# A change to a kernel

A Trainium2 kernel in Tile for eight cores. Each change is traced through the code before it is run; then its result is given, and at the end why.

## The inputs

From the reference program:

~~~python
kernel_name = 'mk_xattn_seq_d2_seqx_r8_c1c2a3'
~~~

The reference program's inputs, by name, type and shape, before any split over the cores:

~~~text
x: bfloat16 [128, 64, 160]
ctx_2048: bfloat16 [128, 64, 256]
L0_xattn_Wq: bfloat16 [160, 160]
L0_xattn_Wk: bfloat16 [160, 256]
L0_xattn_Wv: bfloat16 [160, 256]
L0_xattn_Wk_ip: bfloat16 [160, 256]
L0_xattn_Wv_ip: bfloat16 [160, 256]
L0_xattn_Wo: bfloat16 [160, 160]
L0_xattn_bo: bfloat16 [160]
L1_xattn_a1_wq: bfloat16 [160, 1280]
L1_xattn_a1_wk: bfloat16 [160, 1280]
L1_xattn_a1_wv: bfloat16 [160, 1280]
L1_xattn_a1_wo: bfloat16 [1280, 160]
L1_xattn_a1_bo: bfloat16 [160]
L1_xattn_a2_wq: bfloat16 [160, 1280]
L1_xattn_a2_wk: bfloat16 [256, 1280]
L1_xattn_a2_wv: bfloat16 [256, 1280]
L1_xattn_a2_wo: bfloat16 [1280, 160]
L1_xattn_a2_bo: bfloat16 [160]
L1_xattn_ff_w1: bfloat16 [160, 1280]
L1_xattn_ff_b1: bfloat16 [1280]
L1_xattn_ff_w2: bfloat16 [640, 160]
L1_xattn_ff_b2: bfloat16 [160]
L1_xattn_ln1_g: bfloat16 [160]
L1_xattn_ln1_b: bfloat16 [160]
L1_xattn_ln2_g: bfloat16 [160]
L1_xattn_ln2_b: bfloat16 [160]
L1_xattn_ln3_g: bfloat16 [160]
L1_xattn_ln3_b: bfloat16 [160]
~~~

## The kernel

This version passes the check below.

~~~python
import ml_dtypes
import numpy as np
from concourse import bass, mybir
BF = mybir.dt.bfloat16
F32 = mybir.dt.float32
I32 = mybir.dt.int32
AF = mybir.ActivationFunctionType
ALU = mybir.AluOpType
NT = 8
G = 2
TPG = NT // G
GT = TPG * 128
SHIFT = (30.0, 40.0, 50.0)
ZLO, ZHI = 1e-32, 1e35
TINY = 2.0**-126
NGOOD = 1024
VH = ((0, 8), (8, 16), (16, 20))
def input_shard_spec():
    return {
        "x": (("core_a", "core_b", "hbm"), None, None),
        "ctx_2048": (("core_a", "core_b", "hbm"), None, None),
    }
def kernel(tc, ins, outs):
    nc = tc.nc
    out = outs[0]
    W = {k.replace("L1_xattn_", ""): v for k, v in ins.items()}
    pools = [
        tc.tile_pool(name="const", bufs=1),
        tc.tile_pool(name="work", bufs=2),
        tc.tile_pool(name="small", bufs=4),
        tc.tile_pool(name="vp", bufs=3),
        tc.tile_pool(name="qk", bufs=5),
        tc.tile_pool(name="t2k", bufs=7),
        tc.tile_pool(name="psum", bufs=8, space=bass.MemoryType.PSUM),
    ]
    const, work, small, vp, qk, t2k, psum = [p.__enter__() for p in pools]
    load = {"act": 0.0, "dve": 0.0}
    def ps_f32():
        return psum.tile([128, 512], F32, tag="ps", name="ps")
    def ps_bf():
        return psum.tile([128, 1024], BF, tag="ps", name="ps")
    def ca(n):
        load["act"] += n * 0.833 + 60
    def cd(n, r=1.0):
        load["dve"] += n * 1.042 / r + 68
    def evac(o, i, n, bf=False):
        a = load["act"] + n * 0.833 + 60
        d = load["dve"] + n * 1.042 / (2 if bf else 1) + 68
        if a <= d:
            nc.scalar.copy(o, i)
            load["act"] = a
        else:
            nc.vector.tensor_copy(out=o, in_=i)
            load["dve"] = d
    ident_d = nc.inline_tensor(np.eye(128, dtype=ml_dtypes.bfloat16), name="ident_c")
    mk = np.zeros((128, 22), np.float32)
    for p in range(128):
        mk[p, (p % 32) // 8] = 1.0
        mk[p, 6 + p // 8] = 1.0
        for v in range(2):
            mk[p, 4 + v] = float((p % 32) // 8 == 2 * ((p // 32) % 2) + v)
    mask_d = nc.inline_tensor(mk, name="mask_c")
    nc.scalar.preload_act_table_set("natural_log_exp_and_others")
    ident = const.tile([128, 128], BF, name="ident")
    mask = const.tile([128, 22], F32, name="mask")
    xf = W["x"][:].rearrange("b s c -> (b s) c").rearrange("(p t) c -> t p c", t=128)
    cf = W["ctx_2048"][:].rearrange("b s c -> (b s) c").rearrange("(p t) c -> t p c", t=128)
    w0 = {}
    cin = [t2k.tile([128, TPG, 256], BF, name="cin", tag="t2k") for g in range(G)]
    xin = [const.tile([128, TPG, 160], BF, name=f"xin{g}") for g in range(G)]
    for nm, kk in (("Wk", 256), ("Wq", 160), ("Wv", 256), ("Wo", 160)):
        w0[nm] = work.tile([128, 2, 256], BF, name="raw" + nm, tag="gt", bufs=4)
    nc.sync.dma_start(out=ident[:], in_=ident_d[:])
    nc.sync.dma_start(out=cin[0][:], in_=cf[:, 0:TPG])
    for nm in ("Wk", "Wq", "Wv", "Wo"):
        nc.scalar.dma_start(out=w0[nm][0:80, :, 0 : W["L0_xattn_" + nm].shape[1]], in_=W["L0_xattn_" + nm][:].rearrange("(k p) c -> p k c", p=80))
    nc.sync.dma_start(out=xin[0][:], in_=xf[:, 0:TPG])
    nc.sync.dma_start(out=mask[:], in_=mask_d[:])
    nc.sync.dma_start(out=cin[1][:], in_=cf[:, TPG:NT])
    nc.sync.dma_start(out=xin[1][:], in_=xf[:, TPG:NT])
    vec = const.tile([16, 256], BF, name="vec")
    nc.vector.memset(vec[:].bitcast(F32), 0.0)
    def bcast_row(nm):
        t = const.tile([128, 160], BF, name="bc_" + nm)
        nc.gpsimd.dma_start(t[:], W[nm][:].unsqueeze(0).broadcast_to([128, 160]))
        return t
    b_o0 = bcast_row("L0_xattn_bo")
    def load_w160(nm, n):
        t = const.tile([128, n], BF, name="w_" + nm)
        nc.sync.dma_start(out=t[:], in_=W[nm][0:128, :])
        if nm == "a1_wv":
            u = const.tile([128, 512], BF, name="wt_" + nm)
            for r, (h0, h1) in enumerate(VH):
                nc.sync.dma_start(out=u[32 * r : 32 * r + 32, 0 : (h1 - h0) * 64], in_=W[nm][128:160, h0 * 64 : h1 * 64])
            return t, u
        u = const.tile([128, 3, 128], BF, name="wt_" + nm)
        for r in range(4):
            nc.sync.dma_start(out=u[32 * r : 32 * r + 32, 0 : (13 - r) // 4, :],
                              in_=W[nm][128:160, :].rearrange("p (c n) -> p c n", n=128)[:, r:10:4, :])
        return t, u
    def load_w256(nm, n):
        t = const.tile([128, 2, n], BF, name="w_" + nm)
        nc.sync.dma_start(out=t[:], in_=W[nm][:].rearrange("(k p) n -> p k n", p=128))
        return t
    def load_wo(nm):
        t = const.tile([128, 10, 160], BF, name="w_" + nm)
        nc.sync.dma_start(out=t[:], in_=W[nm][:].rearrange("(k p) n -> p k n", p=128))
        return t
    for i, nm in enumerate(("ln1_g", "ln1_b", "ln2_g", "ln2_b", "ln3_g", "ln3_b")):
        nc.gpsimd.dma_start(vec[i : i + 1, 0:160], W[nm][:].unsqueeze(0))
        nc.gpsimd.dma_start(
            vec[i : i + 1, 160:256].rearrange("o (r c) -> o r c", r=3),
            W[nm][128:160].unsqueeze(0).unsqueeze(0).broadcast_to([1, 3, 32]),
        )
    nc.gpsimd.dma_start(vec[6:16, 0:128], W["ff_b1"][:].rearrange("(r c) -> r c", r=10))
    wk2 = load_w256("a2_wk", 1280)
    wv2 = load_w256("a2_wv", 1280)
    wq1 = load_w160("a1_wq", 1280)
    wk1 = load_w160("a1_wk", 1280)
    wv1 = load_w160("a1_wv", 1280)
    b_a1 = bcast_row("a1_bo")
    b_a2 = bcast_row("a2_bo")
    b_f2 = bcast_row("ff_b2")
    wo1 = load_wo("a1_wo")
    wq2 = load_w160("a2_wq", 1280)
    wo2 = load_wo("a2_wo")
    wf1 = load_w160("ff_w1", 1280)
    wf2 = const.tile([128, 5, 160], BF, name="wf2")
    nc.sync.dma_start(out=wf2[:], in_=W["ff_w2"][:].rearrange("(k p) n -> p k n", p=128))
    v0blk = const.tile([128, NT * 2, 10, 18], BF, name="v0blk")
    nc.vector.memset(v0blk[:].bitcast(F32), 0.0)
    nc.vector.memset(v0blk[0:64, :, :, 8:9], 1.0)
    nc.vector.memset(v0blk[64:128, :, :, 17:18], 1.0)
    NPT = 6
    ptb = [const.tile([128, 8, 128], BF, name=f"ptb{i}") for i in range(NPT)]
    for t in ptb:
        nc.gpsimd.memset(t[:], TINY)
    ptn = [0]
    vcol = const.tile([128, 32], F32, name="vcol")
    def wT(nm, nk):
        t = const.tile([128, nk, 256], BF, name="T" + nm)
        raw = w0[nm]
        width = W["L0_xattn_" + nm].shape[1]
        ps = ps_bf()
        for k in range(nk):
            kw = min(128, width - 128 * k)
            for b in range(2):
                nc.tensor.transpose(ps[0:kw, k * 256 + 80 * b : k * 256 + 80 * b + 80], raw[0:80, b, 128 * k : 128 * k + kw], ident[0:80, 0:80])
        for k in range(nk):
            kw = min(128, width - 128 * k)
            if kw < 128:
                nc.vector.memset(t[:, k, :].bitcast(F32), 0.0)
            nc.vector.tensor_copy(out=t[0:kw, k, 0:160], in_=ps[0:kw, k * 256 : k * 256 + 160])
            nc.vector.tensor_copy(
                out=t[0:kw, k, 160:256].rearrange("p (r c) -> p r c", r=3),
                in_=ps[0:kw, k * 256 + 128 : k * 256 + 160].unsqueeze(1).broadcast_to([kw, 3, 32]),
            )
        return t
    xres = const.tile([128, NT, 160], F32, name="xres")
    good = const.tile([128, 6], F32, name="good")
    gtot = const.tile([128, 1], F32, name="gtot")
    gsum = const.tile([128, 2], BF, name="gsum")
    evf = const.tile([128, 8, 2], BF, name="evf")
    ones = const.tile([128, 1], F32, name="ones")
    nc.gpsimd.memset(ones[:], 1.0)
    rzall = const.tile([128, 3, NT, 20], F32, name="rzall")
    y = xin
    perm = const.tile([128, 2, 192], BF, name="perm")
    nc.gpsimd.memset(perm[:].bitcast(F32), 0.0)
    for sh in range(2):
        nc.gpsimd.tensor_copy(out=perm[:, sh, 64:128], in_=ident[:, sh:128:2])
    ctxT = [const.tile([128, 2, GT], BF, name=f"ctxT{g}") for g in range(G)]
    T0 = {}
    st = [dict() for _ in range(G)]
    def ln_a(g, li, bias, pr, newton=False):
        d = st[g]
        if pr == 0:
            d[("nh", li)] = t2k.tile([128, TPG, 256], BF, name="nh", tag="t2k")
            if li == 3:
                d["xb"] = t2k.tile([128, TPG, 256], BF, name="xb", tag="t2k")
        nh = d[("nh", li)]
        mv = small.tile([128, 2, 2], F32, name="mv")
        for k in range(2):
            sx = small.tile([128, 6], F32, name="st")
            nc.vector.bn_stats(out=sx[:], in_=xres[:, g * TPG + 2 * pr + k, :])
            nc.vector.bn_aggr(out=mv[:, k, :], in_=sx[:])
            cd(160)
            cd(10)
        rstd = small.tile([128, 2], F32, name="rstd")
        if newton:
            ve = small.tile([128, 2], F32, name="ve")
            ta = small.tile([128, 2], F32, name="ta")
            nc.vector.tensor_scalar(out=ve[:], in0=mv[:, :, 1], scalar1=1e-5, scalar2=None, op0=ALU.add)
            nc.vector.tensor_scalar(out=ta[:].bitcast(I32), in0=ve[:].bitcast(I32), scalar1=1, scalar2=None, op0=ALU.logical_shift_right)
            nc.vector.tensor_scalar(out=rstd[:].bitcast(I32), in0=ta[:].bitcast(I32), scalar1=-1, scalar2=0x5F3759DF, op0=ALU.mult, op1=ALU.add)
            for _ in range(3):
                nc.vector.tensor_tensor(out=ta[:], in0=rstd[:], in1=rstd[:], op=ALU.mult)
                nc.vector.scalar_tensor_tensor(out=ta[:], in0=ta[:], scalar=-0.5, in1=ve[:], op0=ALU.mult, op1=ALU.mult)
                nc.vector.scalar_tensor_tensor(out=rstd[:], in0=ta[:], scalar=1.5, in1=rstd[:], op0=ALU.add, op1=ALU.mult)
            cd(700)
        else:
            lnv = small.tile([128, 2], F32, name="lnv")
            nc.scalar.activation(lnv[:], mv[:, :, 1], AF.Ln, bias=1e-5)
            nc.scalar.activation(rstd[:], lnv[:], AF.Exp, scale=-0.5)
            ca(200)
        for k in range(2):
            i = 2 * pr + k
            xt = xres[:, g * TPG + i, :]
            kw = dict(scalar1=mv[:, k, 0:1], scalar2=rstd[:, k : k + 1], op0=ALU.subtract, op1=ALU.mult)
            nc.vector.tensor_scalar(out=nh[:, i, 0:128], in0=xt[:, 0:128], **kw)
            nc.vector.tensor_scalar(out=nh[:, i, 128:256].rearrange("p (r c) -> p r c", r=4),
                                    in0=xt[:, 128:160].unsqueeze(1).broadcast_to([128, 4, 32]), **kw)
            cd(250)
            cd(60)
        for k in range(2):
            p = g * TPG + 2 * pr + k
            nc.gpsimd.tensor_tensor(out=d["xb"][:, 2 * pr + k, 0:160] if li == 3 else xres[:, p, :], in0=xres[:, p, :], in1=bias[:], op=ALU.add)
    def ln_b(g, li, t0=0, t1=TPG):
        nh = st[g][("nh", li)]
        ps = [ps_bf(), ps_bf()]
        n = (t1 - t0) * 128
        for k in range(2):
            for i in range(t0, t1):
                o = (i - t0) * 128
                nc.tensor.transpose(ps[k][:, o : o + 128], nh[:, i, 128 * k : 128 * k + 128], ident[:])
        if t0 == 0:
            st[g]["nT"] = [work.tile([128, GT], BF, name=f"nT{k}", bufs=3) for k in range(2)]
        nT = st[g]["nT"]
        c = 2 * (li - 1)
        ts = slice(128 * t0, 128 * t1)
        nc.vector.tensor_scalar(out=nT[0][:, ts], in0=ps[0][:, 0:n], scalar1=vcol[:, c : c + 1], scalar2=vcol[:, c + 1 : c + 2],
                                op0=ALU.mult, op1=ALU.add)
        nc.scalar.activation(nT[1][:, ts], ps[1][:, 0:n], AF.Identity, scale=vcol[:, 16 + c : 17 + c], bias=vcol[:, 17 + c : 18 + c])
        cd(n, 2)
        ca(n + 200)
    def unit160(items):
        banks = [ps_f32() for _ in items]
        for b, (lhs, rhs, lt, rt, w) in enumerate(items):
            nc.tensor.matmul(banks[b][:, 0:w], lt, rt, start=True, stop=False)
        for b, (lhs, rhs, lt, rt, w) in enumerate(items):
            nc.tensor.matmul(banks[b][:, 0:w], lhs, rhs, start=False, stop=True)
        return banks
    def tail_item(g, wt, c, ts=slice(0, GT)):
        w, u = wt
        nT = st[g]["nT"]
        r = slice(32 * (c % 4), 32 * (c % 4) + 32)
        return (w[:, c * 128 : c * 128 + 128], nT[0][:, ts], u[r, c // 4, :], nT[1][r, ts], ts.stop - ts.start)
    def projT_unit(g, chunks):
        chunks = sorted(chunks, key=lambda z: z[2] % 4)
        banks = unit160([tail_item(g, wt, c) for _, wt, c in chunks])
        for (dst, _, c), ps in zip(chunks, banks):
            evac(dst[:, c, :], ps[:], 512)
    def projV_unit(g, V, wv, i):
        nT = st[g]["nT"]
        w, u = wv
        ts = slice(128 * i, 128 * i + 128)
        items = []
        for r, (h0, h1) in enumerate(VH):
            n = (h1 - h0) * 64
            rs = slice(32 * r, 32 * r + 32)
            items.append((nT[0][:, ts], w[:, h0 * 64 : h1 * 64], nT[1][rs, ts], u[rs, 0:n], n))
        for (h0, h1), ps in zip(VH, unit160(items)):
            evac_v(V, i, h0, h1, ps)
    def evac_v(V, i, h0, h1, ps):
        n = (h1 - h0) * 64
        evac(V[:, i, h0:h1, 0:64], ps[:, 0:n].rearrange("p (h d) -> p h d", d=64), n)
    def new_v():
        V = vp.tile([128, TPG, 20, 65], BF, name="V", tag="V")
        nc.gpsimd.memset(V[:, :, :, 64:65], 1.0)
        return V
    def new_qk():
        return qk.tile([128, 10, GT], BF, name="QK", tag="qk")
    def seg_qkv1(g):
        d = st[g]
        def first():
            d["Q"], d["K"], d["V"] = new_qk(), new_qk(), new_v()
        units = [[("Q", c) for c in range(0, 4)], [("K", c) for c in range(0, 4)], [("Q", c) for c in range(4, 8)],
                 [("K", c) for c in range(4, 8)], [("Q", 8), ("Q", 9), ("K", 8), ("K", 9)]]
        segs = []
        for u, cs in enumerate(units):
            def f(u=u, cs=cs):
                if u == 0:
                    first()
                if u == 4:
                    for n in ("Q", "K"):
                        projT_unit(g, [(d[n], wq1 if n == "Q" else wk1, c) for n2, c in cs if n2 == n])
                else:
                    projT_unit(g, [(d[n], wq1 if n == "Q" else wk1, c) for n, c in cs])
            segs.append(f)
        for i in range(TPG):
            segs.append(lambda i=i: projV_unit(g, d["V"], wv1, i))
        return segs
    def seg_q2(g):
        d = st[g]
        segs = []
        for cs in (range(0, 4), range(4, 8), range(8, 10)):
            def f(cs=cs):
                if cs[0] == 0:
                    d["Q2"] = new_qk()
                projT_unit(g, [(d["Q2"], wq2, c) for c in cs])
            segs.append(f)
        return segs
    def seg_kv2(g):
        d = st[g]
        segs = []
        for c in range(0, 10, 2):
            def f(c=c):
                if c == 0:
                    d["K2"], d["V2"] = new_qk(), new_v()
                for cc in (c, c + 1):
                    ps = ps_f32()
                    for k in range(2):
                        nc.tensor.matmul(ps[:], wk2[:, k, cc * 128 : cc * 128 + 128], ctxT[g][:, k, :], start=(k == 0), stop=(k == 1))
                    evac(d["K2"][:, cc, :], ps[:], 512)
            segs.append(f)
        for i in range(TPG):
            def f(i=i):
                for h0, h1 in VH:
                    ps = ps_f32()
                    n = (h1 - h0) * 64
                    for k in range(2):
                        nc.tensor.matmul(ps[:, 0:n], ctxT[g][:, k, 128 * i : 128 * i + 128], wv2[:, k, h0 * 64 : h1 * 64],
                                         start=(k == 0), stop=(k == 1))
                    evac_v(d["V2"], i, h0, h1, ps)
            segs.append(f)
        return segs
    def safe_softmax(scores, scale, v_of, dh, out_ap):
        H2 = [slice(0, 64), slice(64, 128)]
        for h4 in range(0, 20, 4):
            ps = ps_f32()
            for k in range(4):
                scores(ps[:, 128 * k : 128 * k + 128], h4 + k)
            v = ps[:].rearrange("p (h k) -> p h k", k=128)
            mx = small.tile([128, 4], F32, name="mx")
            sub = work.tile([128, 4, 64], F32, name="sub", tag="gt", bufs=4)
            P = work.tile([128, 4, 128], BF, name="P", tag="gt", bufs=4)
            nc.vector.memset(P[:].bitcast(F32), 0.0)
            for r in H2:
                nc.vector.tensor_reduce(out=mx[r, :], in_=v[r, :, r], axis=mybir.AxisListType.X, op=ALU.max)
                nc.vector.tensor_tensor(out=sub[r, :, :], in0=v[r, :, r], in1=mx[r, :].unsqueeze(2).broadcast_to([64, 4, 64]), op=ALU.subtract)
                nc.scalar.activation(P[r, :, r], sub[r, :, :], AF.Exp, scale=scale)
            pp = ps_bf()
            for k in range(4):
                nc.tensor.transpose(pp[:, 128 * k : 128 * k + 128], P[:, k, :], ident[:])
            PT = work.tile([128, 4, 128], BF, name="PTs", tag="gt", bufs=4)
            nc.vector.tensor_copy(out=PT[:].rearrange("p h q -> p (h q)"), in_=pp[:, 0:512])
            po = ps_f32()
            for k in range(4):
                nc.tensor.matmul(po[:, (dh + 1) * k : (dh + 1) * (k + 1)], PT[:, k, :], v_of(h4 + k), start=True, stop=True)
            pov = po[:, 0 : 4 * (dh + 1)].rearrange("p (h e) -> p h e", e=dh + 1)
            rz = small.tile([128, 4], F32, name="rzs")
            nc.vector.reciprocal(out=rz[:], in_=pov[:, :, dh])
            nc.vector.tensor_tensor(out=out_ap[:, h4 : h4 + 4, :], in0=pov[:, :, 0:dh], in1=rz[:].unsqueeze(2).broadcast_to([128, 4, dh]), op=ALU.mult)
    def safe_l0(g):
        d = st[g]
        p0 = g * TPG
        xr = t2k.tile([128, TPG, 256], BF, name="xr", tag="t2k")
        nc.sync.dma_start(out=xr[:, :, 0:160], in_=xf[:, p0 : p0 + TPG])
        for r in range(3):
            nc.vector.tensor_copy(out=xr[:, :, 160 + 32 * r : 192 + 32 * r], in_=xr[:, :, 128:160])
        nc.vector.tensor_tensor(out=xres[:, p0 : p0 + TPG, :], in0=xr[:, :, 0:160], in1=b_o0[:].unsqueeze(1).broadcast_to([128, TPG, 160]), op=ALU.add)
        ps = ps_bf()
        for k in range(2):
            for i in range(TPG):
                o = k * 512 + i * 128
                nc.tensor.transpose(ps[:, o : o + 128], xr[:, i, 128 * k : 128 * k + 128], ident[:])
        xT = t2k.tile([128, 2, GT], BF, name="xT", tag="t2k")
        nc.vector.tensor_copy(out=xT[:], in_=ps[:].rearrange("p (k t) -> p k t", k=2))
        qk0 = []
        for w, xin_t in ((T0["Wq"], xT), (T0["Wk"], ctxT[g])):
            dst = t2k.tile([128, 2, GT], BF, name="qk0", tag="t2k")
            for c in range(2):
                pq = ps_f32()
                for k in range(2):
                    nc.tensor.matmul(pq[:], w[:, k, c * 128 : c * 128 + 128], xin_t[:, k, :], start=(k == 0), stop=(k == 1))
                nc.vector.tensor_copy(out=dst[:, c, :], in_=pq[:])
            qk0.append(dst)
        q0, k0 = qk0
        d["on0"] = t2k.tile([128, TPG, 256], BF, name="on0", tag="t2k")
        nc.vector.memset(d["on0"][:, :, 160:256], 0.0)
        for i in range(TPG):
            cs = slice(128 * i, 128 * i + 128)
            pv0 = ps_f32()
            for k in range(2):
                nc.tensor.matmul(pv0[:, 0:160], ctxT[g][:, k, cs], T0["Wv"][:, k, 0:160], start=(k == 0), stop=(k == 1))
            V0 = small.tile([128, 20, 9], BF, name="V0s", bufs=2)
            nc.vector.memset(V0[:, :, 8:9], 1.0)
            nc.vector.tensor_copy(out=V0[:, :, 0:8], in_=pv0[:, 0:160].rearrange("p (h e) -> p h e", e=8))
            def scores(o, h, cs=cs):
                km = small.tile([128, 128], BF, name="kms", bufs=2)
                nc.vector.tensor_scalar(out=km[:], in0=k0[:, h // 16, cs], scalar1=mask[:, 6 + h % 16 : 7 + h % 16], scalar2=None, op0=ALU.mult)
                nc.tensor.matmul(o, q0[:, h // 16, cs], km[:], start=True, stop=True)
            safe_softmax(scores, float(1.0 / np.sqrt(8.0)), lambda h, V0=V0: V0[:, h, :], 8,
                         d["on0"][:, i, 0:160].rearrange("p (h e) -> p h e", e=8))
        for f in seg_l0(g)[-2:]:
            f()
    def safe_group(g):
        d = st[g]
        safe_l0(g)
        ln_b(g, 1)
        for f in seg_qkv1(g):
            f()
        for f in seg_attn(g, "Q", "K", "V", wo1, 2, b_a2, False, safe=True):
            f()
        ln_b(g, 2)
        for f in seg_kv2(g) + seg_q2(g):
            f()
        for f in seg_attn(g, "Q2", "K2", "V2", wo2, 3, b_f2, False, safe=True):
            f()
        ln_b(g, 3)
        yf = t2k.tile([128, TPG, 256], BF, name="yf", tag="t2k")
        d["yf"] = yf[:].rearrange("p a b -> p (a b)")[:, 0:640]
        for f in seg_ff(g, 0, TPG, d["yf"].rearrange("p (a b) -> p a b", b=160)):
            f()
    def seg_attn(g, Qn, Kn, Vn, wo, li, bias, by_dma, safe=False):
        d = st[g]
        pj = [(i, j) for i in range(TPG) for j in range(10)]
        loc = {}
        def S(u):
            ps = [ps_f32(), ps_f32()]
            pt = ptb[ptn[0] % NPT]
            ptn[0] += 1
            for s, (i, j) in enumerate(pj[4 * u : 4 * u + 4]):
                for hp in range(2):
                    r = slice(64 * hp, 64 * hp + 64)
                    nc.tensor.matmul(ps[hp][:, 128 * s : 128 * s + 128], d[Kn][r, j, 128 * i : 128 * i + 128],
                                     d[Qn][r, j, 128 * i : 128 * i + 128], start=True, stop=True)
                    loc[(i, 2 * j + hp)] = (pt, 4 * hp + s)
            for hp in range(2):
                v = ps[hp][:].rearrange("p (s q) -> p s q", q=128)
                for bp in range(2):
                    r = slice(64 * bp, 64 * bp + 64)
                    nc.scalar.activation(pt[r, 4 * hp : 4 * hp + 4, r], v[r, :, r], AF.Exp, bias=-SHIFT[li - 1], scale=0.125)
                    ca(256)
        def PV(i):
            on = work.tile([128, 20, 64], BF, name="On", tag="oo", bufs=6)
            d[("on", i)] = on
            for h0, h1 in ((0, 7), (7, 14), (14, 20)):
                n = h1 - h0
                po = ps_f32()
                for h in range(h0, h1):
                    pt, sl = loc[(i, h)]
                    nc.tensor.matmul(po[:, (h - h0) * 65 : (h - h0) * 65 + 65], pt[:, sl, :], d[Vn][:, i, h, :], start=True, stop=True)
                pov = po[:, 0 : n * 65].rearrange("p (j d) -> p j d", d=65)
                rz = rzall[:, li - 1, g * TPG + i, h0:h1]
                nc.vector.reciprocal(out=rz, in_=pov[:, :, 64])
                nc.vector.tensor_tensor(out=on[:, h0:h1, :], in0=pov[:, :, 0:64], in1=rz.unsqueeze(2).broadcast_to([128, n, 64]), op=ALU.mult)
                cd(n * 64)
                cd(40)
        def T(i):
            on = d[("on", i)]
            OT = work.tile([128, 10, 128], BF, name="OT", tag="oo", bufs=6)
            d[("OT", i)] = OT
            if by_dma:
                nc.sync.dma_start_transpose(out=OT[:], in_=on[:].rearrange("p h d -> p (h d)"))
                return
            for b in range(2):
                ps = ps_bf()
                for j in range(5):
                    nc.tensor.transpose(ps[:, j * 128 : j * 128 + 128], on[:, 2 * (5 * b + j) : 2 * (5 * b + j) + 2, :].rearrange("p j d -> p (j d)"), ident[:])
                evac(OT[:, 5 * b : 5 * b + 5, :], ps[:, 0:640].rearrange("p (j q) -> p j q", q=128), 640, True)
        def WO(i):
            p = g * TPG + i
            pw = ps_f32()
            for j in range(10):
                nc.tensor.matmul(pw[:, 0:160], d[("OT", i)][:, j, :], wo[:, j, :], start=(j == 0), stop=(j == 9))
            nc.vector.tensor_tensor(out=xres[:, p, :], in0=pw[:, 0:160], in1=xres[:, p, :], op=ALU.add)
            cd(160)
            if i % 2 == 1:
                ln_a(g, li, bias, i // 2, newton=(li == 3 and g == 1))
        def safe_PV(i):
            cs = slice(128 * i, 128 * i + 128)
            on = work.tile([128, 20, 64], BF, name="On", tag="oo", bufs=6)
            d[("on", i)] = on
            def scores(o, h):
                r = slice(64 * (h % 2), 64 * (h % 2) + 64)
                nc.tensor.matmul(o, d[Qn][r, h // 2, cs], d[Kn][r, h // 2, cs], start=True, stop=True)
            safe_softmax(scores, 0.125, lambda h: d[Vn][:, i, h, :], 64, on[:])
        if safe:
            return [f for i in range(TPG) for f in (lambda i=i: safe_PV(i), lambda i=i: T(i), lambda i=i: WO(i))]
        return [
            lambda: (S(0), S(1)), lambda: (S(2), S(3)), lambda: (PV(0), T(0) if by_dma else None),
            lambda: (S(4), S(5)), lambda: (PV(1), T(1) if by_dma else T(0)),
            lambda: (S(6), S(7)), lambda: (WO(0), PV(2), T(2) if by_dma else T(1)),
            lambda: (S(8), S(9)), lambda: (WO(1), PV(3), T(3) if by_dma else T(2)),
            lambda: (WO(2), None if by_dma else T(3)), lambda: WO(3),
        ]
    def seg_l0(g):
        d = st[g]
        p0 = g * TPG
        def a0():
            xr = t2k.tile([128, TPG, 256], BF, name="xr", tag="t2k")
            nc.vector.tensor_copy(out=xr[:, :, 0:160], in_=xin[g][:])
            for r in range(3):
                nc.vector.tensor_copy(out=xr[:, :, 160 + 32 * r : 192 + 32 * r], in_=xin[g][:, :, 128:160])
            for i in range(TPG):
                nc.gpsimd.tensor_tensor(out=xres[:, p0 + i, :], in0=xin[g][:, i, :], in1=b_o0[:], op=ALU.add)
            ps = ps_bf()
            for k in range(2):
                for i in range(TPG):
                    nc.tensor.transpose(ps[:, k * 512 + i * 128 : k * 512 + i * 128 + 128], cin[g][:, i, 128 * k : 128 * k + 128], ident[:])
            evac(ctxT[g][:], ps[:].rearrange("p (k t) -> p k t", k=2), 1024, True)
            ps = ps_bf()
            for k in range(2):
                for i in range(TPG):
                    nc.tensor.transpose(ps[:, k * 512 + i * 128 : k * 512 + i * 128 + 128], xr[:, i, 128 * k : 128 * k + 128], ident[:])
            xT = t2k.tile([128, 2, GT], BF, name="xT", tag="t2k")
            evac(xT[:], ps[:].rearrange("p (k t) -> p k t", k=2), 1024, True)
            d["xT"] = xT
        def kq(which):
            w, src = (T0["Wk"], ctxT[g]) if which == "k0" else (T0["Wq"], d["xT"])
            dst = t2k.tile([128, 2, GT], BF, name=which, tag="t2k")
            for c in range(2):
                ps = ps_f32()
                for k in range(2):
                    nc.tensor.matmul(ps[:], w[:, k, c * 128 : c * 128 + 128], src[:, k, :], start=(k == 0), stop=(k == 1))
                evac(dst[:, c, :], ps[:], 512)
            d[which] = dst
            if which == "k0":
                km = work.tile([128, 2 * TPG, 4, 64], BF, name="km", tag="km", bufs=2)
                km1 = work.tile([128, TPG, 2, 64], BF, name="km1", bufs=2)
                for v in range(4):
                    nc.vector.tensor_scalar(out=km[:, :, v, :], in0=dst[:, 0, :].rearrange("p (b k) -> p b k", k=64),
                                            scalar1=mask[:, v : v + 1], scalar2=None, op0=ALU.mult)
                    cd(200)
                for bp in range(2):
                    r = slice(64 * bp, 64 * bp + 64)
                    for v in range(2):
                        nc.vector.tensor_scalar(out=km1[r, :, v, :], in0=dst[r, 1, :].rearrange("p (i b k) -> p i b k", b=2, k=64)[:, :, bp, :],
                                                scalar1=mask[r, 4 + v : 5 + v], scalar2=None, op0=ALU.mult)
                        cd(100)
                d["km"], d["km1"] = km, km1
        def v0():
            for bb in range(2):
                ps = ps_f32()
                for b4 in range(4):
                    b = 4 * bb + b4
                    for hp in range(2):
                        for k in range(2):
                            nc.tensor.matmul(ps[64 * hp : 64 * hp + 64, b4 * 80 : b4 * 80 + 80],
                                             ctxT[g][:, k, b * 64 : b * 64 + 64],
                                             T0["Wv"][:, k, 0:160].rearrange("p (j h d) -> p h j d", h=2, d=8)[:, hp],
                                             start=(k == 0), stop=(k == 1))
                for hp in range(2):
                    evac(v0blk[64 * hp : 64 * hp + 64, g * 2 * TPG + 4 * bb : g * 2 * TPG + 4 * bb + 4, :, 9 * hp : 9 * hp + 8].rearrange("p b j d -> p (b j) d"),
                         ps[64 * hp : 64 * hp + 64, 0:320].rearrange("p (bj d) -> p bj d", d=8), 320)
        def s0(i, half):
            km, km1, q0 = d["km"], d["km1"], d["q0"]
            pts = d.setdefault(("pts", i), {})
            ps = [ps_f32(), ps_f32()]
            if half == 0:
                d[("pt", i)] = work.tile([128, 2, 2, 320], BF, name="pt", tag="oo", bufs=6)
            pt = d[("pt", i)][:, half]
            for s in range(5):
                for bk in range(2):
                    rg = 2 * half + bk
                    r = slice(32 * rg, 32 * rg + 32)
                    if s < 4:
                        bp, v = s // 2, s % 2
                        jj, c = 2 * rg + v, 0
                        lt = km[r, 2 * i + bp, 2 * v : 2 * v + 2, :]
                    else:
                        bp, jj, c = half, 8 + bk, 1
                        lt = km1[r, i, :, :]
                    t0 = i * 128 + bp * 64
                    nc.tensor.matmul(ps[bk][:, s * 64 : s * 64 + 64], lt.rearrange("p v k -> p (v k)"), q0[r, c, t0 : t0 + 64], start=True, stop=True)
                    pts[(bp, jj)] = pt[:, bk, s * 64 : s * 64 + 64]
            for bk in range(2):
                nc.scalar.activation(pt[:, bk, :], ps[bk][:, 0:320], AF.Exp, bias=-SHIFT[0], scale=float(1.0 / np.sqrt(8.0)))
                ca(320)
        def pv0(i0):
            if i0 == 0:
                d["on0"] = t2k.tile([128, TPG, 256], BF, name="on0", tag="t2k")
                nc.gpsimd.memset(d["on0"][:, :, 160:256], 0.0)
            for i in (i0, i0 + 1):
                po = ps_f32()
                for (bp, jj), sl in sorted(d[("pts", i)].items(), key=lambda z: (z[0][1], z[0][0])):
                    nc.tensor.matmul(po[64 * bp : 64 * bp + 64, jj * 18 : jj * 18 + 18],
                                     sl, v0blk[:, 2 * (p0 + i) + bp, jj, :], start=True, stop=True)
                pov = po[:, 0:180].rearrange("p (h d) -> p h d", d=9)
                rz = rzall[:, 0, p0 + i, :]
                nc.vector.tensor_scalar(out=rz, in0=pov[:, :, 8], scalar1=TINY, scalar2=None, op0=ALU.max)
                nc.vector.reciprocal(out=rz, in_=rz)
                cd(120)
                nc.vector.tensor_tensor(out=d["on0"][:, i, 0:160].rearrange("p (h d) -> p h d", d=8), in0=pov[:, :, 0:8],
                                        in1=rz.unsqueeze(2).broadcast_to([128, 20, 8]), op=ALU.mult)
                cd(160)
        def t0():
            on = d["on0"]
            ps = ps_bf()
            for k in range(2):
                for i in range(TPG):
                    nc.tensor.transpose(ps[:, k * 512 + i * 128 : k * 512 + i * 128 + 128], on[:, i, 128 * k : 128 * k + 128], ident[:])
            oT = t2k.tile([128, 2, GT], BF, name="oT", tag="t2k")
            evac(oT[:], ps[:].rearrange("p (k t) -> p k t", k=2), 1024, True)
            d["oT"] = oT
        def wo0():
            for pr in range(2):
                pw = ps_f32()
                for i in range(2):
                    t = 2 * pr + i
                    for k in range(2):
                        nc.tensor.matmul(pw[:, i * 160 : i * 160 + 160], d["oT"][:, k, t * 128 : t * 128 + 128],
                                         T0["Wo"][:, k, 0:160], start=(k == 0), stop=(k == 1))
                nc.vector.tensor_tensor(out=xres[:, p0 + 2 * pr : p0 + 2 * pr + 2, :], in0=pw[:, 0:320].rearrange("p (i c) -> p i c", c=160),
                                        in1=xres[:, p0 + 2 * pr : p0 + 2 * pr + 2, :], op=ALU.add)
                cd(320)
            for pr in range(2):
                ln_a(g, 1, b_a1, pr)
        segs = [a0, lambda: kq("k0"), lambda: kq("q0"), v0]
        for i in range(TPG):
            for half in range(2):
                segs.append(lambda i=i, half=half: s0(i, half))
                if i == 2 and half == 0:
                    segs.append(lambda: pv0(0))
        segs += [lambda: pv0(2), t0, wo0]
        return segs
    def seg_ff(g, t0, t1, dst=None):
        d = st[g]
        ts = slice(128 * t0, 128 * t1)
        n = 128 * (t1 - t0)
        def f1(cs):
            order = sorted([(c + 5, 0) for c in cs] + [(c, 1) for c in cs], key=lambda z: z[0] % 4)
            banks = dict(zip(order, unit160([tail_item(g, wf1, c, ts) for c, _ in order])))
            for c in cs:
                gt = work.tile([128, GT], BF, name="gt", bufs=4)
                nc.scalar.activation(gt[:, 0:n], banks[(c + 5, 0)][:, 0:n], AF.Gelu, bias=vcol[:, 11 + c : 12 + c])
                ca(n + 140)
                nc.vector.scalar_tensor_tensor(out=d["aT"][:, c, ts], in0=banks[(c, 1)][:, 0:n], scalar=vcol[:, 6 + c : 7 + c], in1=gt[:, 0:n],
                                               op0=ALU.add, op1=ALU.mult)
                cd(n + 60)
        def f2(pr):
            pw = ps_f32()
            p = g * TPG + 2 * pr
            for sh in range(2):
                o = pw[:, sh * 160 : sh * 160 + 160]
                for t in range(2):
                    nc.tensor.matmul(o, perm[:, sh, 64 - 64 * t : 192 - 64 * t], d["xb"][:, 2 * pr + t, 0:160], start=(t == 0), stop=False)
                for c in range(5):
                    nc.tensor.matmul(o, d["aT"][:, c, 256 * pr + sh : 256 * pr + 256 : 2], wf2[:, c, :], start=False, stop=(c == 4))
            evac((y[g] if dst is None else dst)[:, 2 * pr : 2 * pr + 2, :], pw[:, 0:320].rearrange("p (i c) -> p i c", c=160), 320)
            if dst is None:
                send(g, pr)
        def first():
            if t0 == 0:
                d["aT"] = work.tile([128, 5, GT], BF, name="aT", tag="km", bufs=2)
            f1((0, 2))
        return [first, lambda: f1((1, 3)), lambda: f1((4,))] + [lambda pr=pr: f2(pr) for pr in range(t0 // 2, t1 // 2)]
    def mix(a, b):
        out = []
        run([lambda f=f: out.append(f) for f in a], [lambda f=f: out.append(f) for f in b])
        return out
    def check_part(a, t0, t1, slot):
        v = rzall[:, a, t0:t1, :]
        mm = small.tile([128, 2], F32, name="mm")
        nc.vector.tensor_reduce(out=mm[:, 0:1], in_=v, axis=mybir.AxisListType.XY, op=ALU.max)
        nc.vector.tensor_reduce(out=mm[:, 1:2], in_=v, axis=mybir.AxisListType.XY, op=ALU.min)
        hi = small.tile([128, 1], F32, name="hi")
        nc.vector.tensor_scalar(out=hi[:], in0=mm[:, 0:1], scalar1=1.0 / ZLO, scalar2=None, op0=ALU.is_lt)
        nc.vector.scalar_tensor_tensor(out=good[:, slot : slot + 1], in0=mm[:, 1:2], scalar=1.0 / ZHI, in1=hi[:], op0=ALU.is_gt, op1=ALU.mult)
        cd(400)
    def run(a, b=()):
        a, b = list(a), list(b)
        n, m = len(a), len(b)
        ib = 0
        for k, f in enumerate(a):
            f()
            while ib < m and (ib + 1) * n <= (k + 1) * m:
                b[ib]()
                ib += 1
        for f in b[ib:]:
            f()
    of = out[:].rearrange("b s c -> (b s) c").rearrange("(r q p s) c -> p q r (s c)", r=8, q=4, s=2)
    cc = None
    ev = {}
    def send(g, pr):
        k = 2 * g + pr
        cc.remote_dma_broadcast_einops(ev[k][:], y[g][:, 2 * pr : 2 * pr + 2, :].rearrange("p a b -> p (a b)"), remote_sem=cc.sems[k],
                                       repeat="R p f -> S p R f")
    def store(k):
        cc.wait_inc(cc.sems[k], 16, acquire=[ev[k][:]])
        for h in range(2):
            nc.sync.dma_start(out=of[:, k, 4 * h : 4 * h + 4], in_=ev[k][:, 4 * h : 4 * h + 4])
    with tc.manual_schedule(engines={mybir.EngineType.PE}):
        for nm in ("Wk", "Wq", "Wv", "Wo"):
            T0[nm] = wT(nm, 2)
        la, lb = seg_l0(0), seg_l0(1)
        k2a, k2b = seg_kv2(0), seg_kv2(1)
        qa, qb = seg_qkv1(0), seg_qkv1(1)
        run(la[0:4])
        run(la[4:], mix(lb[0:7], k2a[0:5]))
        pv = ps_bf()
        nc.tensor.transpose(pv[:, 0:16], vec[:, 0:128], ident[0:16, 0:16])
        nc.tensor.transpose(pv[:, 16:32], vec[:, 128:256], ident[0:16, 0:16])
        nc.vector.tensor_copy(out=vcol[:], in_=pv[:, 0:32])
        run(lb[7:10], k2a[5:9])
        ln_b(0, 1)
        run(lb[10:], qa[0:5])
        a1a, a1b = [seg_attn(g, "Q", "K", "V", wo1, 2, b_a2, True) for g in range(G)]
        run(qa[5:])
        run(a1a[0:2])
        ln_b(1, 1)
        run(a1a[2:9], qb)
        run([a1b[0], a1b[1], a1a[9], a1b[2], a1b[3], a1a[10]], k2b[0:2])
        run(a1b[4:9], [k2b[2], lambda: ln_b(0, 2)] + seg_q2(0))
        a2a, a2b = [seg_attn(g, "Q2", "K2", "V2", wo2, 3, b_f2, g == 0) for g in range(G)]
        run([a2a[0], a2a[1], k2b[3], a1b[9], a2a[2], a2a[3], a1b[10]], k2b[4:6])
        run(a2a[4:9], k2b[6:9] + [lambda: ln_b(1, 2)])
        et = [qk.tile([128, 2, 8, 320], BF, name="ev", tag="qk") for g in range(G)]
        for k in range(4):
            ev[k] = et[k // 2][:, k % 2]
        with tc.collective(replica_groups=[list(range(8))], shared_outs=[e[:] for e in et] + [evf[:]], sems=5) as cc:
            fa, fb0, fb1 = seg_ff(0, 0, 4), seg_ff(1, 0, 2), seg_ff(1, 2, 4)
            with tc.manual_schedule(engines={mybir.EngineType.PE, mybir.EngineType.Activation}):
                q2b = seg_q2(1)
                run([q2b[0], q2b[1], a2a[9], a2b[0], q2b[2], a2b[1], a2a[10], a2b[2], a2b[3], a2b[4], a2b[5]])
                ln_b(0, 3)
                run([a2b[7], a2b[6], fa[0], a2b[8]])
                run(fa[1:])
                store(0)
                store(1)
                ln_b(1, 3, 0, 2)
                for slot, (a, t0, t1) in enumerate(((0, 0, NT), (1, 0, TPG), (1, TPG, NT), (2, 0, 2), (2, 2, TPG))):
                    check_part(a, t0, t1, slot)
                run([a2b[9], fb0[0], a2b[10]])
                run(fb0[1:])
                check_part(2, TPG, NT, 5)
                nc.vector.tensor_reduce(out=gtot[:], in_=good[:], axis=mybir.AxisListType.X, op=ALU.min)
                nc.vector.tensor_copy(out=gsum[:], in_=gtot[:].broadcast_to([128, 2]))
                cc.remote_dma_broadcast_einops(evf[:], gsum[:], remote_sem=cc.sems[4], repeat="R p f -> S p R f")
                ln_b(1, 3, 2, 4)
                store(2)
                run(fb1)
                store(3)
                cc.wait_inc(cc.sems[4], 16, acquire=[evf[:]])
                ge = const.tile([128, 1], F32, name="ge")
                nc.vector.tensor_reduce(out=ge[:], in_=evf[:, :, 0], axis=mybir.AxisListType.X, op=ALU.add)
                pg = ps_f32()
                nc.tensor.matmul(pg[0:1, 0:1], ge[:], ones[:], start=True, stop=True)
                gi = const.tile([1, 1], I32, name="gi")
                nc.vector.tensor_copy(out=gi[:], in_=pg[0:1, 0:1])
    ok = nc.values_load(gi[0:1, 0:1], min_val=0, max_val=1024)
    with tc.If(ok < NGOOD):
        for g in range(G):
            safe_group(g)
        ef = [qk.tile([128, 8, 640], BF, name="evs", tag="qk") for g in range(G)]
        with tc.collective(replica_groups=[list(range(8))], shared_outs=[e[:] for e in ef], sems=G) as cc:
            for g in range(G):
                cc.remote_dma_broadcast_einops(ef[g][:], st[g]["yf"], remote_sem=cc.sems[g], repeat="R p f -> S p R f")
            for g in range(G):
                cc.wait_inc(cc.sems[g], 16, acquire=[ef[g][:]])
        for g in range(G):
            for pr in range(2):
                nc.sync.dma_start(out=of[:, 2 * g + pr], in_=ef[g][:, :, 320 * pr : 320 * pr + 320])
    for p in reversed(pools):
        p.__exit__(None, None, None)
~~~

## The check

Each version is built for the chip and then run in the instruction-level simulator with its race detector on. The run must end, and the outputs must be finite and agree with the reference within bounds. A version can fail by a data race, a semaphore race, a deadlock, NaN or inf, wrong values, a read of memory that it has not written, or a refusal by the build. The simulator fills memory that was never written with NaN and refuses most reads of bytes that still belong to an earlier tile. Tile gives a tile its slot at its first write; tiles of one tag take their slots in the order in which the code first writes them, while other ready work may be reordered; a deadlock over slots is found when the kernel is built. The race detector takes semaphore waits and drains, with what follows from them, as order. Queue order serves between TensorE's matmuls and transposes, except in the row-tile case below; on another engine it does not order a compute instruction's write after an earlier compute instruction's read, whatever the distance. It also counts as data races, when nothing orders them, two engines on one PSUM bank and 32-partition quadrant, reads included; two matmuls from different row tiles of one tiling mode into one bank and quadrant; and two Pool instructions in which different Q7 cores both read or both write the same 16 partitions, the cores being counted from each operand's start partition. A wait on an engine's compute instruction covers its earlier compute instructions. Most reads of SBUF or PSUM bytes last written under another tensor's name are refused, padding included.

## Change 1, to the kernel above

~~~diff
--- before.py
+++ after.py
@@ -10,7 +10,7 @@
 G = 2
 TPG = NT // G
 GT = TPG * 128
-SHIFT = (30.0, 40.0, 50.0)
+SHIFT = (30.0, 40.0, 300.0)
 ZLO, ZHI = 1e-32, 1e35
 TINY = 2.0**-126
 NGOOD = 1024
~~~

### Trace

1. One hunk, one constant: `SHIFT[2]` goes from 50.0 to 300.0. It is read in `seg_attn`'s `S(u)` as `bias=-SHIFT[li - 1]`, which at li=3 means the second attention (`a2a`, `a2b`). No shape, tag, slot, semaphore or index changes. Downstream it touches `ptb`, `rzall[:, 2]`, `good`, `gi` and the branch `tc.If(ok < NGOOD)`.

2. Is the new bias operand legal? The same call already takes -40.0 and -50.0, and the Trainium skill states that ACTIVATE takes bias as an immediate or a per-partition pointer. A float of -300.0 is the same form, so the build sees nothing new.

3. What does the exp give? The passing version has its Z inside [1e-32, 1e35] at shift 50, if its guard held. The same scores with another 250 subtracted give ln Z between about -324 and -169. The smallest fp32 normal is about e^-87, so every diagonal entry of `pt` becomes 0.

4. Does 1/Z become inf? `nc.gpsimd.memset(t[:], TINY)` fills the off-diagonal blocks, and `S` writes only `pt[r, ..., r]`. Each query column therefore keeps 64 entries of 2^-126, and the ones column of V sums them to 2^-120. The reciprocal is 2^120, about 1.3e36, below 3.4e38. The numerator is at most about 2^-120 times |V|, so `on` is finite. NaN and inf close here: garbage, but finite.

5. Does the garbage reach the output? `store(k)` writes it, but `check_part(2, ...)` runs for slots 3, 4 and 5. The max 1.3e36 tested `is_lt` 1/ZLO = 1e32 gives hi = 0, and the min test times hi gives good = 0. `gtot` = 0, `gsum` = 0 on each of eight cores, the sum in `pg` is 0 and `gi` = 0. Then `ok < 1024` holds on every core and the fallback runs, rewriting the whole output. Wrong values are not settled by the fast path; the fallback decides.

6. Fallback, first part. `safe_l0` writes `xr[:, :, 0:160]` by DMA and columns 160 to 255 by three copies, so the transposes read written bytes. `T0`, `ctxT`, `mask`, `b_o0` are const tiles. Its `scores` multiplies the full 128 rows of `q0` by a masked `km`, so there is one row tile for every head. P is memset to 0 and the max is subtracted, so Z is at least 1. This part closes by those lines.

7. Fallback, second part: `safe_PV`. Its `scores(o, h)` uses `r = slice(64 * (h % 2), 64 * (h % 2) + 64)` and `matmul(o, d[Qn][r, h // 2, cs], d[Kn][r, h // 2, cs], ...)`. In `safe_softmax`, one `ps = ps_f32()` serves four heads: `scores(ps[:, 128 * k : 128 * k + 128], h4 + k)`. At h4 = 0: h=0 uses rows 0-63, columns 0-127; h=1 uses rows 64-127, columns 128-255; h=2 rows 0-63; h=3 rows 64-127. A middle trip, h4 = 8, and the last, h4 = 16, alternate the same way. All outputs cover 128 partitions of one 2 KiB bank.

8. Is there an order between h=0 and h=1? They have the same mode (64 rows by 128 columns) and different row tiles, in one bank and in every quadrant. The Trainium skill's PSUM page says different row tiles cannot access one bank at the same time and that software must synchronise them. Tile gives two TensorE instructions only queue order, which does not serve across row tiles. No wait lies between them, since both operands are ready before the first. By contrast, the fast path's `S` gives each hp its own `ps[hp]`, and `s0` gives each bk its own `ps[bk]`. The suspicion stands: a PSUM race in the first `safe_PV(0)`.

9. Remaining places: `unit160` mixes a 128-row matmul with a 32-row one in each bank, which is another mode, with only one row tile per bank. The `evs` tiles hold 8*640 = 5120 elements, as `qk` tiles do, and the second collective waits on its own semaphores. Those raise no separate fault.

10. Weighing: the shift should force the fallback in every run, and the fallback's numbers should come out right. The alternating row tiles in one bank are met well before its output DMAs and hold on every schedule. The forecast is a data race on PSUM, with a pass possible only if the detector does not pair those matmuls.

Verdict before the run: it fails with a data race (chance of passing: 21 in 100).

### Result

The version failed with a data race.

~~~text
concourse.bass_interp.WorkerRaceCondition: Worker process crashed during simulation: 1 (exit code 1), 2 (exit code 1), 3 (exit code 1), 4 (exit code 1), 5 (exit code 1), 6 (exit code 1), 7 (exit code 1), 8 (exit code 1)
Worker 1 raised bass_rust.PsumBankConflict: PSUM bank conflict (core 0): PE WRITE(ps_4427) and the earlier PE WRITE(ps_4427) both use PSUM bank 3, partitions 0-31, and nothing orders them: the earlier instruction is PE instruction #4191 and engine PE is only synchronized with PE instructions through #4165. PSUM collision: two Tensor Engine matmuls from different row tiles (stationary operands at SBUF partitions 0 and 64, tiling mode 64x128) write the same PSUM bank quadrant (partitions 0-127 and 0-127) without ordering. The PE array runs different row tiles of one tiling mode concurrently; on  [cut]
Prior Instruction I-4428 :  PE Matmult wait:S[Activation_88]>=393 out=[dt.float32@ps_4427_set:[[512, 128], [1, 128]]] in=[dt.bfloat16@QK_4295_set:[[5120, 64], [1, 128]], dt.bfloat16@QK_4294_set:[[5120, 64], [1, 128]]] start_tensor_calc=True stop_tensor_calc=True tile_size=(64, 128) tile_position=(0, 0) ldweights=False  layer=timed_kernel
Current Instruction I-4429 :  PE Matmult out=[dt.float32@ps_4427_set+128:[[512, 128], [1, 128]]] in=[dt.bfloat16@QK_4295_set+327680:[[5120, 64], [1, 128]], dt.bfloat16@QK_4294_set+327680:[[5120, 64], [1, 128]]] start_tensor_calc=True stop_tensor_calc=True tile_size=(64, 128) tile_position=(64, 0) ldweights=False  layer=timed_kernel
Prior Instruction Traceback:
File "kernel.py", line 745, in kernel
safe_group(g)
File "kernel.py", line 404, in safe_group
f()
File "kernel.py", line 480, in <lambda>
return [f for i in range(TPG) for f in (lambda i=i: safe_PV(i), lambda i=i: T(i), lambda i=i: WO(i))]
~~~

## Trying a fix

Steps 7 and 8 found this fault: I-4428 and I-4429 are h=0 and h=1 of `safe_PV`, at partitions 0 and 64, mode 64x128, both writing `ps_4427`. A repair can give every head one row tile, as `safe_l0` does, keeping `safe_softmax` and its bank unchanged.

~~~diff
--- before.py
+++ after.py
@@ -388,5 +388,5 @@
             nc.vector.tensor_copy(out=V0[:, :, 0:8], in_=pv0[:, 0:160].rearrange("p (h e) -> p h e", e=8))
             def scores(o, h, cs=cs):
-                km = small.tile([128, 128], BF, name="kms", bufs=2)
+                km = small.tile([128, 128], BF, name="kms", tag="kms", bufs=2)
                 nc.vector.tensor_scalar(out=km[:], in0=k0[:, h // 16, cs], scalar1=mask[:, 6 + h % 16 : 7 + h % 16], scalar2=None, op0=ALU.mult)
                 nc.tensor.matmul(o, q0[:, h // 16, cs], km[:], start=True, stop=True)
@@ -475,5 +475,8 @@
             def scores(o, h):
                 r = slice(64 * (h % 2), 64 * (h % 2) + 64)
-                nc.tensor.matmul(o, d[Qn][r, h // 2, cs], d[Kn][r, h // 2, cs], start=True, stop=True)
+                km = small.tile([128, 128], BF, name="kms", tag="kms", bufs=2)
+                nc.vector.memset(km[:].bitcast(F32), 0.0)
+                nc.vector.tensor_copy(out=km[r, :], in_=d[Kn][r, h // 2, cs])
+                nc.tensor.matmul(o, d[Qn][:, h // 2, cs], km[:], start=True, stop=True)
             safe_softmax(scores, 0.125, lambda h: d[Vn][:, i, h, :], 64, on[:])
         if safe:
~~~

All score matmuls now take 128 rows, so one bank sees one row tile and queue order serves. The other head's rows meet zeros in `km`, so each score is unchanged while Q is finite. The `kms` slots exist already, so space does not grow. The risk is a second fault further down the fallback: the interleaved groups of `f2` outside the manual schedule, or the last collective. The known fault closes, so a pass is likelier than not. Chance of passing: 75 in 100.

The patched version passed the check.

The run confirms that the fallback now finishes without a race and with values within bounds; the patched version was not run on a chip. The patch cures the fault: every head in `safe_PV` uses one row tile. "All score matmuls" is too wide, as `S` keeps 64 rows. Nor does the code write the groups of `f2` interleaved: its loop over `sh` closes one group before it opens the next. The patch adds a memset and a copy per head. The explicit `tag="kms"` in `safe_l0` was not tested alone.

## Why change 1 failed

The rule is that of the Trainium skill's PSUM page: different row tiles may not access one bank at the same time, measured as error 1004 at four or more fp32 columns per matmul. These have 128, so on a chip the run would be expected to end with that error (not run). The same lines stand in the passing kernel, where `tc.If(ok < NGOOD)` protected them: at shift 50 the guard holds and the arm is not executed.

The trace in hindsight. The forecast was right. Steps 7 and 8 decided it, with step 5 supplying the arm being taken; those steps hold. Step 6's "Z is at least 1" holds too, since the maximum entry gives exp(0) = 1. The result settles that the fallback runs and that the detector pairs those matmuls. That the fallback's numbers come out right, as step 10 expected, is supported by the patched version passing.

To carry over. When a changed constant can flip a runtime guard, trace the arm that then runs as new code; there, check that matmuls from different row tiles of one tiling mode do not write one PSUM bank and quadrant with nothing ordering them.
